# A change to a kernel

A Trainium2 kernel in raw Bass. Each change is traced through the code before it is run; then its result is given, and at the end why.

## The inputs

From the reference program:

~~~python
kernel_name = 'mk_decoder_preln_d2_seqx_r4_004f61'
~~~

The reference program's inputs, by name, type and shape:

~~~text
x: float32 [32, 100, 256]
ctx_768: float32 [32, 361, 192]
mask_BxS2_bk0: bool [32, 361]
mask_1x1xSxS2_bk0: bool [1, 1, 100, 361]
L0_attn_w_qkv: float32 [256, 768]
L0_attn_w_proj: float32 [256, 256]
L0_xattn_ln_x_g: float32 [192]
L0_xattn_ln_x_b: float32 [192]
L0_xattn_ln_l_g: float32 [256]
L0_xattn_ln_l_b: float32 [256]
L0_xattn_qn_g: float32 [64]
L0_xattn_kn_g: float32 [64]
L0_xattn_Wq: float32 [256, 256]
L0_xattn_Wkv: float32 [512, 192]
L0_xattn_Wlkv: float32 [512, 256]
L0_xattn_Wo: float32 [256, 256]
L0_xattn_bo: float32 [256]
L0_ffn_in_proj_w: float32 [768, 256]
L0_ffn_in_proj_b: float32 [768]
L0_ffn_out_proj_w: float32 [256, 256]
L0_ffn_out_proj_b: float32 [256]
L0_ffn_gate_w: float32 [8, 256]
L0_ffn_gate_b: float32 [8]
L0_ffn_expert_w: float32 [8, 256, 256]
L0_ffn_expert_b: float32 [8, 256]
L0_ffn_ln1_w: float32 [256]
L0_ffn_ln1_b: float32 [256]
L0_ffn_ln2_w: float32 [256]
L0_ffn_ln2_b: float32 [256]
L1_attn_wq: float32 [256, 256]
L1_attn_bq: float32 [256]
L1_attn_wk: float32 [256, 256]
L1_attn_bk: float32 [256]
L1_attn_wv: float32 [256, 256]
L1_attn_bv: float32 [256]
L1_attn_wo: float32 [256, 256]
L1_attn_bo: float32 [256]
L1_attn_w1: float32 [16, 256]
L1_attn_b1: float32 [256]
L1_attn_w2: float32 [256, 16]
L1_attn_b2: float32 [16]
L1_attn_hadamard: float32 [8, 8]
L1_attn_rot: float32 [16, 8, 3]
L1_xattn_ln_gamma: float32 [256]
L1_xattn_ln_beta: float32 [256]
L1_xattn_Wq: float32 [256, 1024]
L1_xattn_Wkv: float32 [192, 2048]
L1_xattn_Wo: float32 [1024, 256]
L1_xattn_bo: float32 [256]
L1_ffn_shared_w1: float32 [1024, 256]
L1_ffn_shared_w2: float32 [256, 1024]
L1_ffn_experts_w1: float32 [8, 1024, 256]
L1_ffn_experts_w2: float32 [8, 256, 1024]
L1_ffn_gate_w: float32 [8, 256]
~~~

## The kernel

This version passes the check below. Parts that the changes do not touch are left out, as marked.

~~~python
from contextlib import ExitStack
import numpy as np
import concourse.bass as bass
from concourse import mybir
ALU = mybir.AluOpType
ACT = mybir.ActivationFunctionType
AX = mybir.AxisListType
F32 = mybir.dt.float32
BF16 = mybir.dt.bfloat16
U8 = mybir.dt.uint8
I32 = mybir.dt.int32
B, S, D = 32, 100, 256
P = 128
DC = D // P
CTX, CD = 361, 192
NH, HD = 16, 16
ROWS = 32
RG = P // ROWS
XH, XD = 4, 64
WH, WD = 16, 64
WI = WH * WD
WM = WI // P
NE = 8
HID = 4 * D
HM = HID // P
LANES = 2
PAIRS = B // LANES
BANK = 512
BANKS = 8 // LANES
MASKED = -1e30
CTX_TILES = [(0, P), (P, P), (2 * P, CTX - 2 * P)]
NT = len(CTX_TILES)
CTX_CHUNKS = [(0, P), (P, CD - P)]
QT = NH // RG
# ... lines 35 to 37 left out
def head_at(r, e, c):
    return 2 * RG * c + 2 * r + e
def semaphores(nc, ctx, phase, names):
    return Fields(**{n: ctx.enter_context(nc.semaphore(f"{phase}_{n}")) for n in names.split()})
def buffers(nc, ctx, phase, **shapes):
    return Fields(**{n: ctx.enter_context(nc.sbuf_tensor(f"{phase}_{n}", s, F32)) for n, s in shapes.items()})
def lanes_of(eng, pair):
    return [(lane, eng.snap(pair * LANES + lane), eng.snap(pair * LANES + lane + 1)) for lane in range(LANES)]
# ... lines 46 to 49 left out
def norm_stats(nc, dve, m, lanes, rows):
    for lane, b, n in lanes:
        nc.vector.bn_stats(m.stats[:, lane, :], rows(lane, b)).then_inc(m.done.stats, 1)
    dve.wait_ge(m.done.stats, lanes[-1][2])
    nc.vector.memset(m.hold[:, :], 0.0)
    for lane, b, n in lanes:
        nc.vector.bn_aggr(m.meanvar[:, lane, :], m.stats[:, lane, :]).then_inc(m.done.meanvar, 1)
# ... lines 57 to 64 left out
def turn(nc, g, out, rows, chunks):
    for c in range(chunks):
        last = nc.tensor.transpose(out[:, c * S:(c + 1) * S], rows[:, c * P:(c + 1) * P], g.ident[0:S, 0:S])
    return last
# ... lines 69 to 76 left out
        m1 = norm_of(nc, ctx, name + "_ln")
# ... lines 78 to 86 left out
        bank = lambda lane, k: g.psum[:, lane * BANKS + k, :]
        banks = lambda lane, a, b: g.psum[:, lane * BANKS + a:lane * BANKS + b, :]
# ... lines 89 to 366 left out
    for lane, b, n in lanes:
# ... lines 368 to 372 left out
    for lane, b, n in lanes:
        dve.wait_ge(z.cmp, n)
        nc.vector.tensor_tensor(u.equal[:, lane, :, :], u.equal[:, lane, :, :], g.before[:, :, :], ALU.mult).then_inc(z.ties, 1)
    for lane, b, n in lanes:
        dve.wait_ge(z.ties, n)
        nc.vector.tensor_tensor(u.above[:, lane, :, :], u.above[:, lane, :, :], u.equal[:, lane, :, :], ALU.add).then_inc(z.behind, 1)
    for lane, b, n in lanes:
        dve.wait_ge(z.behind, n)
        nc.vector.reduce_sum(u.rank[:, lane, :], u.above[:, lane, :, :], AX.X).then_inc(z.rank, 1)
def normed_cross_phase(nc, g, w, ctx_in):
    KT = NT + 1
    KEYS = NT * P + S
    PAD = (CTX, NT * P)
    width = [P] * NT + [S]
    with ExitStack() as ctx:
# ... lines 388 to 400 left out
        t.heads, t.headsT = t.y, t.qT
        bias = ctx.enter_context(nc.sbuf_tensor("cross_bias", [B, KEYS], BF16))
        pick = ctx.enter_context(nc.sbuf_tensor("cross_pick", [B, LANES, S], BF16))
        m1, m2 = norm_of(nc, ctx, "cross_ln"), norm_of(nc, ctx, "cross_ln_l")
        bank = lambda lane, k: g.psum[:, lane * BANKS + k, :]
        banks = lambda lane, a, b: g.psum[:, lane * BANKS + a:lane * BANKS + b, :]
# ... lines 407 to 555 left out
        def _(dve):
# ... lines 557 to 562 left out
            with dve.Fori(0, PAIRS) as pair:
# ... lines 564 to 629 left out
                for lane, b, n in lanes:
                    dve.wait_ge(s.rowsum, n)
                    o = bank(lane, 0)[0:S, 0:XH * (XD + 1)].rearrange("s (h d) -> s h d", d=XD + 1)
                    nc.vector.tensor_tensor(t.heads[:, lane, :].rearrange("s (h d) -> s h d", d=XD), o[:, :, 0:XD],
                                            t.rowsum[:, lane, :].unsqueeze(2).broadcast_to([S, XH, XD]), ALU.mult).then_inc(s.heads, 1)
                for lane, b, n in lanes:
                    dve.wait_ge(s.proj_ready, n)
                    nc.vector.tensor_tensor(g.x[:, b, :], g.x[:, b, :], bank(lane, 2)[0:S, 0:D], ALU.add)
TWO_PI_HI = float(np.float32(6.28125))
# ... lines 639 to 664 stand in the diff
            nc.gpsimd.memset(t.sin[:, :, :], 0.0).then_inc(s.filled, 1)
            with pool.Fori(0, PAIRS) as pair:
                for lane, b, n in lanes_of(pool, pair):
                    norm_root(nc, pool, g, m1, lane, n)
# ... lines 669 to 741 stand in the diff
            act.wait_ge(s.angle, 1)
            nc.scalar.activation(t.sin[:, 0:NQ // 2, :], t.angle[:, :, :], ACT.Sin).then_inc(s.sine, 1)
# ... lines 744 to 770 stand in the diff
            nc.vector.tensor_scalar(t.turns[:, :, :], w.rot[:, :, :], 0.25 / np.pi, None, ALU.mult).then_inc(s.turns, 1)
            dve.wait_ge(s.turns, 1)
            nc.vector.tensor_copy(whole[:, :, :], t.turns[:, :, :]).then_inc(s.whole_i, 1)
            dve.wait_ge(s.whole_i, 1)
            nc.vector.tensor_copy(t.turns[:, :, :], whole[:, :, :]).then_inc(s.whole, 1)
            nc.vector.tensor_scalar(t.near[:, :, :], w.rot[:, :, :], 0.5, None, ALU.mult).then_inc(s.whole, 1)
            dve.wait_ge(s.whole, 2)
            nc.vector.scalar_tensor_tensor(t.near[:, :, :], t.turns[:, :, :], -TWO_PI_HI, t.near[:, :, :], ALU.mult, ALU.add).then_inc(s.near, 1)
            dve.wait_ge(s.near, 1)
            nc.vector.scalar_tensor_tensor(t.near[:, :, :], t.turns[:, :, :], -TWO_PI_LO, t.near[:, :, :], ALU.mult, ALU.add).then_inc(s.near, 1)
            dve.wait_ge(s.near, 2)
            nc.vector.tensor_scalar(t.angle[:, :, :], t.near[:, :, :], PI_BELOW, -PI_BELOW, ALU.min, ALU.max).then_inc(s.angle, 1)
            dve.wait_ge(s.angle, 1)
            nc.vector.scalar_tensor_tensor(t.size[:, :, :], t.angle[:, :, :], -1.0, t.angle[:, :, :], ALU.mult, ALU.max).then_inc(s.size, 1)
            dve.wait_ge(s.size, 1)
            nc.vector.tensor_scalar(t.size[:, :, :], t.size[:, :, :], -1.0, float(np.pi / 2), ALU.mult, ALU.add).then_inc(s.size, 1)
            for e in range(2):
# ... lines 788 to 862 stand in the diff
KM = WM
MADE = [("k", 0), ("k", 1), ("k", 2), ("k", 3), ("y", 0), ("k", 4), ("k", 5), ("k", 6), ("k", 7), ("q", 0), ("q", 1)] + [
    ("v", 2 * j + half) for j in range(len(WIDE_TILES)) for half in range(2)]
# ... lines 866 to 868 left out
def wide_cross_phase(nc, g, w, ctxT_in):
    TMAX = WIDE_TILES[0][1]
    with ExitStack() as ctx:
# ... lines 872 to 879 left out
        bias = ctx.enter_context(nc.sbuf_tensor("wide_bias", [S, CTX], BF16))
        m1 = norm_of(nc, ctx, "wide_ln")
        scores = lambda i: g.psum[0:S, i % 2 * ITEM:(i % 2 + 1) * ITEM, 0:CTX]
        turned, out_bank, make_bank = lambda j: g.psum[:, 4 + j, :], g.psum[:, 6, :], g.psum[:, 7, :]
# ... lines 884 to 894 left out
        FIRST = (0, 0, 1, 1)
# ... lines 896 to 913 left out
        def _(pe):
# ... lines 915 to 918 left out
            def make(batch, u):
                lane, b, n, pairs = batch
# ... lines 921 to 943 left out
            def score(batch, i):
                lane, b, n, pairs = batch
# ... lines 946 to 950 left out
                for j in range(ITEM):
                    h = i * ITEM + j
                    rows = slice(WD * (h % 2), WD * (h % 2 + 1))
                    last = nc.tensor.matmul(scores(i)[:, j, :], t.qT[rows, lane, h // 2, :], t.kT[rows, lane, h // 2, :], start=False, stop=True)
                last.then_inc(a[i].scores_ready, 1)
            def heads_out(batch, i):
                lane, b, n, pairs = batch
# ... lines 958 to 1016 left out
        def keep(eng, copy, scaled, batch, u):
            lane, b, n, pairs = batch
            kind, i = MADE[u]
            eng.wait_ge(made[u], n)
            if kind == "y":
                for c in range(DC):
                    last = nc.scalar.activation(t.yT[:, lane, c, :], make_bank[:, c * S:(c + 1) * S], ACT.Identity,
                                                bias=w.ln[:, DC + c:DC + c + 1], scale=w.ln[:, c:c + 1])
# ... lines 1025 to 1028 left out
            else:
                kw, heads = WIDE_TILES[i // 2][1], slice(i % 2 * WH // 2, (i % 2 + 1) * WH // 2)
# ... lines 1031 to 1033 left out
        def _(act):
# ... lines 1035 to 1044 left out
            def run(batch, after):
                lane, b, n, pairs = batch
                for i in range(ITEMS):
                    end = i == ITEMS - 1
                    if not end:
                        weigh(batch, i + 1)
                    elif after:
                        weigh(after, 0)
                    if 2 * i < BETWEEN:
                        keep_by_act(after, 2 * i)
                    elif end:
                        keep_by_act(after, BETWEEN)
                    act.wait_ge(a[i].turned_ready, n)
                    nc.scalar.copy(t.probsT[:, i % 2, 0, :], turned(0)[0:TMAX, 0:NT * S]).then_inc(a[i].probsT_act, 1)
                    if 2 * i < BETWEEN:
                        keep_by_act(after, 2 * i + 1)
                    elif end:
                        keep_by_act(after, BETWEEN + 1)
                keep_by_act(after, BETWEEN + 2)
                act.wait_ge(s.headsT_ready, n)
                nc.scalar.copy(t.headsT[:, lane, 0:4, :], four(turned(0))).then_inc(s.headsT_act, 1)
                keep_by_act(after, BETWEEN + 3)
                keep_by_act(after, BETWEEN + 4)
# ... lines 1068 to 1072 left out
        def _(dve):
# ... lines 1074 to 1086 left out
            def stats(batch):
                norm_stats(nc, dve, m1, [batch[0:3]], lambda lane, b: g.x[:, b, :])
            def apply(batch):
                lane, b, n, pairs = batch
                norm_apply(nc, dve, m1, lane, n, t.y[:, lane, :], g.x[:, b, :], s.y)
# ... lines 1092 to 1094 left out
            def divide(batch, i):
                lane, b, n, pairs = batch
# ... lines 1097 to 1101 left out
            def run(batch, after):
                lane, b, n, pairs = batch
                if after:
                    stats(after)
                for i in range(ITEMS):
                    end = i == ITEMS - 1
                    if not end:
# ... lines 1109 to 1115 stand in the diff
                    elif end:
                        keep_by_dve(after, BETWEEN)
                    dve.wait_ge(a[i].turned_ready, n)
                    nc.vector.tensor_copy(t.probsT[:, i % 2, 1, :], turned(1)[0:TMAX, 0:NT * S]).then_inc(a[i].probsT_dve, 1)
                    if i > 0:
                        divide(batch, i - 1)
                    if 2 * i < BETWEEN:
                        keep_by_dve(after, 2 * i + 1)
                    elif end:
                        keep_by_dve(after, BETWEEN + 1)
                divide(batch, ITEMS - 1)
                keep_by_dve(after, BETWEEN + 2)
                dve.wait_ge(s.headsT_ready, n)
                nc.vector.tensor_copy(t.headsT[:, lane, 4:8, :], four(turned(1))).then_inc(s.headsT_dve, 1)
                keep_by_dve(after, BETWEEN + 3)
                dve.wait_ge(s.proj_ready, n)
                nc.vector.scalar_tensor_tensor(g.x[:, b, :], out_bank[0:S, 0:D], t.any[:, :], g.x[:, b, :], ALU.mult, ALU.add).then_inc(s.added, 1)
                keep_by_dve(after, BETWEEN + 4)
# ... lines 1134 to 1142 left out
UT = UNIT * S
UNITS = B // UNIT
def gate_phase(nc, g, w, f):
    with ExitStack() as ctx:
# ... lines 1147 to 1150 left out
        m1 = norm_of(nc, ctx, "gate_ln")
        bank = lambda lane, k: g.psum[:, lane * BANKS + k, :]
# ... lines 1153 to 1222 left out
def experts_phase(nc, g, w, f, w1_in, w2_in):
    with ExitStack() as ctx:
# ... lines 1225 to 1229 left out
        out_ready, scaled, added = (s.out_ready0, s.out_ready1), (s.scaled0, s.scaled1), (s.added0, s.added1)
# ... lines 1231 to 1282 left out
        def _(pool):
            with pool.Fori(0, EXPERTS // RING) as turn_:
                for k in range(RING):
                    with pool.Fori(0, UPAIRS) as pair:
                        for lane, unit, n in units(pool, turn_, k, pair):
                            for c in range(DC):
                                pool.wait_ge(scaled[c], pool.snap(n + 1))
                                part = f.sum[:, c, bass.ds(unit * UT, UT)]
# ... lines 1291 to 1313 left out
        bank = lambda lane, k: g.psum[:, lane * BANKS + k, :]
# ... lines 1315 to 1350 left out
def decoder(nc, i, out):
    with ExitStack() as ctx:
# ... lines 1353 to 1355 left out
                            before=sb("before", [S, NE, NE]), eps=sb("eps", [P, 1]), neg_half=sb("neg_half", [P, 32]))
        g.psum = ctx.enter_context(nc.psum_tensor("banks", [P, 8, BANK], F32))
# ... lines 1358 to 1368 left out
        with ExitStack() as late, ExitStack() as early:
# ... lines 1370 to 1380 left out
            cross_w = Fields(**{n: weight(early, "cross", "cross_" + n, shape) for n, shape in dict(
                q=[P, DC, D], kv0=[P, 2 * D], kv1=[CD - P, 2 * D], lkv=[P, DC, 2 * D], proj=[P, DC, D], proj_b=[1, D], ln_l=[P, 2 * DC],
                ln_x0=[P, 2], ln_x1=[CD - P, 2], qn_g=[P, 1], kn_g=[P, 1]).items()}, mask=weight(early, "cross", "cross_mask", [B, CTX], U8))
            mix_w = Fields(**{n: weight(early, "mix", "mix_" + n, shape) for n, shape in dict(
# ... lines 1385 to 1392 stand in the diff
            normed_cross_phase(nc, g, cross_w, i["ctx"])
            clear_semaphores(nc)
            causal_phase(nc, g, mix_w, True)
# ... lines 1396 to 1413 left out
def constants():
    f = np.float32
    short = lambda v: (v.astype(f).view(np.uint32) >> 16).astype(np.uint16)
    i = np.arange(S)
    inv = (1.0 / f(10000.0) ** (np.arange(0, HD, 2, dtype=f) / f(HD))).astype(f)
    ang = (i.astype(f)[:, None] * inv[None, :]).astype(f)
# ... lines 1420 to 1431 stand in the diff
    a = {n: np.asarray(v) for n, v in inputs.items()}
    rows = lambda m: np.ascontiguousarray(m.reshape(m.shape[0] // P, P, m.shape[1]).transpose(1, 0, 2))
    cols = lambda v: np.ascontiguousarray(v.reshape(-1, P).T)
    wide = lambda v: np.ascontiguousarray(np.broadcast_to(v, (S, v.shape[-1])))
    arrays = dict(constants(), x=a["x"],
# ... lines 1437 to 1441 left out
        ctx=a["ctx_768"], cross_mask=a["mask_BxS2_bk0"],
        cross_q=rows(a["L0_xattn_Wq"].T), cross_kv0=np.ascontiguousarray(a["L0_xattn_Wkv"].T[0:P]), cross_kv1=np.ascontiguousarray(a["L0_xattn_Wkv"].T[P:CD]),
        cross_lkv=rows(a["L0_xattn_Wlkv"].T), cross_proj=rows(a["L0_xattn_Wo"].T), cross_proj_b=a["L0_xattn_bo"].reshape(1, D),
        cross_ln_l=np.concatenate([cols(a["L0_xattn_ln_l_g"]), cols(a["L0_xattn_ln_l_b"])], 1),
        cross_ln_x0=np.stack([a["L0_xattn_ln_x_g"][0:P], a["L0_xattn_ln_x_b"][0:P]], 1), cross_ln_x1=np.stack([a["L0_xattn_ln_x_g"][P:], a["L0_xattn_ln_x_b"][P:]], 1),
        cross_qn_g=np.tile(a["L0_xattn_qn_g"], P // XD).reshape(P, 1), cross_kn_g=np.tile(a["L0_xattn_kn_g"], P // XD).reshape(P, 1),
# ... lines 1448 to 1456 stand in the diff
        wide_proj_b=a["L1_xattn_bo"].reshape(1, D), wide_ln=np.concatenate([cols(a["L1_xattn_ln_gamma"]), cols(a["L1_xattn_ln_beta"])], 1),
        moe_gate=rows(a["L1_ffn_gate_w"].T),
        moe_w1=np.stack([rows(m.T) for m in [a["L1_ffn_shared_w1"], *a["L1_ffn_experts_w1"]]]),
# ... lines 1460 to 1466 left out
~~~

## The check

Each version is built for the chip and then run in the instruction-level simulator with its race detector on. The run must end, and the outputs must be finite and agree with the reference within bounds. A version can fail by a data race, a semaphore race, a deadlock, NaN or inf, wrong values, a read of memory that it has not written, or a refusal by the build. The simulator fills memory that was never written with NaN and refuses most reads of bytes that still belong to an earlier tile. The race detector takes semaphore waits and drains, with what follows from them, as order. Queue order serves between TensorE's matmuls and transposes, except in the row-tile case below; on another engine it does not order a compute instruction's write after an earlier compute instruction's read, whatever the distance. It also counts as data races, when nothing orders them, two engines on one PSUM bank and 32-partition quadrant, reads included; two matmuls from different row tiles of one tiling mode into one bank and quadrant; and two Pool instructions in which different Q7 cores both read or both write the same 16 partitions, the cores being counted from each operand's start partition. A wait on an engine's compute instruction covers its earlier compute instructions. Most reads of SBUF or PSUM bytes last written under another tensor's name are refused, padding included.

## Change 1, to the kernel above

~~~diff
--- before.py
+++ after.py
@@ -639,26 +639,48 @@
 TWO_PI_LO = float(2 * np.pi - 6.28125)
 PI_BELOW = float(np.nextafter(np.float32(np.pi), np.float32(0)))
 NQ = 8
+ROTATED = NH // RG
+SETS = 2
+GROUPS = [(lane, part) for part in (1, 0) for lane in range(LANES)]
+VROWS = 32
 def rotation_phase(nc, g, w):
-    ROUNDS = 8
+    STEPS = len(GROUPS) * RG
     with ExitStack() as ctx:
-        s = semaphores(nc, ctx, "rot", "filled folded_ready folded turns whole_i whole near angle size cosine sine k_bias y yT_ready yT qkv_ready q kv "
-                       "vectors_ready vectors turned mixed_im mixed squares norms kT_ready kmax kmin spread_in spread_ready ends inverse ratios ratio mean_ready heads "
-                       "headsT_ready headsT proj_ready")
-        h_ready = [ctx.enter_context(nc.semaphore(f"rot_tanh_in_ready{k}")) for k in range(ROUNDS)]
-        h_done = [ctx.enter_context(nc.semaphore(f"rot_tanh{k}")) for k in range(ROUNDS)]
-        VW = 2 * NQ
-        t = buffers(nc, ctx, "rot", y=[S, LANES, D], yT=[P, LANES, DC, S], q=[P, LANES, 2, 2 * DC * S], v=[S, LANES, D],
-                    h=[P, LANES, 2, DC, 2, QT * S], w2=[P, DC, VW], b2=[S, VW], k_bias=[P, 2, DC], cos=[S, PAIRS, NH], sin=[S, PAIRS, NH],
-                    turns=[S, 4, NH], near=[S, 4, NH], angle=[S, 4, NH], size=[S, 4, NH],
-                    vec=[S, LANES, 2, NH, VW], by_cos=[S, LANES, 2, NH, NQ], by_sin=[S, LANES, 2, NH, NQ], mixed=[S, LANES, 2, NH, NQ],
-                    norms=[S, LANES, 2, NH], ends=[NH, LANES, 2], spread=[NH, LANES, 2, NH], span=[S, LANES, 2, NH],
-                    ratios=[S, LANES, 2, NH], inverse=[S, LANES, 2, NH], ratio=[S, LANES, NH], heads=[S, LANES, D], headsT=[P, LANES, DC, S])
-        whole = ctx.enter_context(nc.sbuf_tensor("rot_whole", [S, 4, NH], I32))
+        s = semaphores(nc, ctx, "rot", "filled folded_ready folded turns whole_i whole near angle size cosine sine k_bias y yT_ready yT mean_ready mean "
+                       "k_norms_ready k_norms kT_ready kmin spread_in spread_ready ends q_norms_ready span inverse ratios ratio heads headsT_ready headsT "
+                       "proj_ready added")
+        each = lambda name, count: [ctx.enter_context(nc.semaphore(f"rot_{name}{k}")) for k in range(count)]
+        qk_ready, q_kept, k_kept, v_ready, v_kept = (each(n, LANES) for n in ("qk_ready", "q_kept", "k_kept", "v_ready", "v_kept"))
+        h_ready, h_done = each("tanh_in_ready", STEPS), each("tanh", STEPS)
+        vectors_ready, turned, mixed_ready, squares = (each(n, len(GROUPS)) for n in ("vectors_ready", "turned", "mixed_ready", "squares"))
+        t = buffers(nc, ctx, "rot", y=[S, LANES, D], yT=[P, LANES, DC, S], q=[P, SETS, LANES, 2, QT * S], v=[S, LANES, D],
+                    h=[P, 2, DC, QT * S], w2=[P, DC, VROWS], b2=[P, 1], k_bias=[P, 2, DC], cos=[P, PAIRS, ROTATED], sin=[P, PAIRS, ROTATED],
+                    turns=[P, 4, ROTATED], near=[P, 4, ROTATED], angle=[P, 4, ROTATED], size=[P, 4, ROTATED],
+                    by_cos=[P, LANES, 2, QT * S], by_sin=[P, LANES, 2, QT * S], squares=[VROWS, LANES, 2, QT * S],
+                    k_norms=[S, LANES, NH], k_ends=[NH, 2 * LANES], spread=[NH, 2 * LANES, NH], ends=[S, 2, LANES * NH], span=[S, 2, LANES * NH],
+                    inverse=[S, 2, LANES * NH], ratios=[S, 2, LANES * NH], ratio=[S, LANES, NH], mean=[S, LANES, D], heads=[S, LANES, D],
+                    headsT=[P, LANES, DC, S])
+        whole = ctx.enter_context(nc.sbuf_tensor("rot_whole", [P, 4, ROTATED], I32))
         m1 = norm_of(nc, ctx, "rot_ln")
-        bank = lambda lane, k: g.psum[:, lane * BANKS + k, :]
-        banks = lambda lane, a, b: g.psum[:, lane * BANKS + a:lane * BANKS + b, :]
+        tanh_in = lambda k, m: g.psum[:, k % 2 * DC + m, 0:QT * S]
+        vec = lambda group: g.psum[:, 4 + group % 2, :]
+        make, side = g.psum[:, 6, :], g.psum[:, 7, :]
+        by_lane = lambda ps: ps[0:S, :].rearrange("s (l d) -> s l d", l=LANES)
+        by_chunk = lambda ps: ps[:, 0:LANES * DC * S].rearrange("p (l c s) -> p l c s", l=LANES, c=DC)
         block = ctx.enter_context(nc.Block())
+        def pair_of(eng, pair):
+            fixed = isinstance(pair, int)
+            at = (lambda e: e) if fixed else eng.snap
+            return pair, at(pair + 1), [(lane, at(pair * LANES + lane), at(pair * LANES + lane + 1)) for lane in range(LANES)]
+        def pairs(eng, run):
+            with eng.Fori(0, PAIRS // SETS - 1) as two:
+                some = [(k % SETS, *pair_of(eng, eng.snap(two * SETS + k))) for k in range(SETS + 1)]
+                for k in range(SETS):
+                    run(some[k], some[k + 1])
+            ends = [(k % SETS, *pair_of(eng, PAIRS - SETS + k)) for k in range(SETS)]
+            run(ends[0], ends[1])
+            run(ends[1], None)
+        FIRST = (0, *pair_of(None, 0))
         @block.gpsimd
         def _(pool):
             nc.gpsimd.memset(t.cos[:, :, :], 1.0).then_inc(s.filled, 1)
@@ -669,73 +691,132 @@
         @block.tensor
         def _(pe):
             pe.wait_ge(g.loaded.rot, g.total.rot)
-            for part in range(2):
+            for c in range(DC):
+                nc.tensor.matmul(make[:, c * VROWS:(c + 1) * VROWS], w.w2T[:, c * P:(c + 1) * P], w.hadamard[:, 0:VROWS], start=True, stop=True)
+            nc.tensor.matmul(side[:, 0:1], w.hadamard[:, :], w.b2[:, :], start=True, stop=True).then_inc(s.folded_ready, 1)
+            pe.wait_ge(s.folded, 1)
+            def make_rows(pr):
+                pe.wait_ge(s.y, pr[3][-1][2])
+                for lane in range(LANES):
+                    last = turn(nc, g, make[:, lane * DC * S:], t.y[:, lane, :], DC)
+                last.then_inc(s.yT_ready, 1)
+            def make_qk(pr, lane):
+                if lane == 0:
+                    pe.wait_ge(s.yT, pr[2])
+                else:
+                    pe.wait_ge(q_kept[lane - 1], pr[2])
+                    pe.wait_ge(k_kept[lane - 1], pr[2])
+                for m in range(2 * DC):
+                    for c in range(DC):
+                        last = nc.tensor.matmul(make[:, m * S:(m + 1) * S], w.qkv[:, c, m * P:(m + 1) * P], t.yT[:, lane, c, :], start=(c == 0), stop=(c == DC - 1))
+                last.then_inc(qk_ready[lane], 1)
+            def make_v(pr, lane):
+                if lane == 0:
+                    pe.wait_ge(q_kept[LANES - 1], pr[2])
+                    pe.wait_ge(k_kept[LANES - 1], pr[2])
+                else:
+                    pe.wait_ge(v_kept[lane - 1], pr[2])
                 for c in range(DC):
-                    at = c * VW + part * NQ
-                    nc.tensor.matmul(bank(0, 0)[:, at:at + NQ], w.w2T[:, part, c * P:(c + 1) * P], w.hadamard[:, :], start=True, stop=True)
-                last = nc.tensor.matmul(bank(0, 1)[0:S, part * NQ:(part + 1) * NQ], w.b2[:, part, :], w.hadamard[:, :], start=True, stop=True)
-            last.then_inc(s.folded_ready, 1)
-            pe.wait_ge(s.folded, 1)
-            with pe.Fori(0, PAIRS) as pair:
-                lanes = lanes_of(pe, pair)
-                for lane, b, n in lanes:
-                    pe.wait_ge(s.y, n)
-                    turn(nc, g, bank(lane, 0), t.y[:, lane, :], DC).then_inc(s.yT_ready, 1)
-                for lane, b, n in lanes:
-                    pe.wait_ge(s.yT, n)
-                    for m in range(2 * DC):
-                        for c in range(DC):
-                            nc.tensor.matmul(bank(lane, 1 if m < DC else 3)[:, m % DC * S:(m % DC + 1) * S], w.qkv[:, c, m * P:(m + 1) * P],
-                                             t.yT[:, lane, c, :], start=(c == 0), stop=(c == DC - 1))
+                    nc.tensor.matmul(make[0:S, 0:D], t.yT[:, lane, c, :], w.qkv[:, c, 2 * D:3 * D], start=(c == 0), stop=False)
+                nc.tensor.matmul(make[0:S, 0:D], g.ones[0:1, 0:S], w.v_b[:, :], start=False, stop=True).then_inc(v_ready[lane], 1)
+            def mean(pr):
+                pe.wait_ge(v_kept[LANES - 1], pr[2])
+                last = nc.tensor.matmul(make[0:S, :], w.uniform[:, :], t.v[:, :, :].rearrange("s l d -> s (l d)"), start=True, stop=True)
+                last.then_inc(s.mean_ready, 1)
+            def first_layer(pr, k):
+                group, r = k // RG, k % RG
+                lane, part = GROUPS[group]
+                if r == 0:
+                    pe.wait_ge((k_kept if part else q_kept)[lane], pr[2])
+                rows = slice(ROWS * r, ROWS * (r + 1))
+                for m in range(DC):
+                    last = nc.tensor.matmul(tanh_in(k, m), w.w1[rows, m * P:(m + 1) * P], t.q[rows, pr[0], lane, part, :], start=True, stop=True)
+                last.then_inc(h_ready[k], 1)
+            def last_layer(pr, k):
+                group, r = k // RG, k % RG
+                if r == 0 and group >= 2:
+                    pe.wait_ge(turned[group - 2], pr[2])
+                pe.wait_ge(h_done[k], pr[2])
+                for m in range(DC):
+                    last = nc.tensor.matmul(vec(group)[VROWS * r:VROWS * (r + 1), 0:QT * S], t.w2[:, m, :], t.h[:, k % 2, m, :], start=(m == 0), stop=(m == DC - 1))
+                if r == RG - 1:
+                    last.then_inc(vectors_ready[group], 1)
+            def mix(pr, group, bank):
+                lane, part = GROUPS[group]
+                if lane == 0:
+                    pe.wait_ge(turned[group], pr[2])
+                    pe.wait_ge(turned[group + 1], pr[2])
+                nc.tensor.matmul(bank[0:VROWS, 0:QT * S], w.real[:, :], t.by_cos[:, lane, part, :], start=True, stop=False)
+                nc.tensor.matmul(bank[0:VROWS, 0:QT * S], w.imag[:, :], t.by_sin[:, 1 - lane, part, :], start=False, stop=True).then_inc(mixed_ready[group], 1)
+            def norms(pr, part, ready):
+                for lane in range(LANES):
+                    pe.wait_ge(squares[GROUPS.index((lane, part))], pr[2])
+                for lane in range(LANES):
+                    for j in range(ROTATED):
+                        at = (lane * ROTATED + j) * RG
+                        last = nc.tensor.matmul(side[0:S, at:at + RG], t.squares[:, lane, part, j * S:(j + 1) * S], w.sum8[:, :], start=True, stop=True)
+                last.then_inc(ready, 1)
+            def run(pr, after):
+                n = pr[2]
+                for k in range(STEPS):
+                    if k < STEPS - 1:
+                        first_layer(pr, k + 1)
+                    elif after:
+                        first_layer(after, 0)
+                    if k == 0:
+                        mean(pr)
+                    elif k == 2 and after:
+                        pe.wait_ge(s.mean, n)
+                        make_rows(after)
+                    elif k == 4 and after:
+                        make_qk(after, 0)
+                    elif k == 11:
+                        norms(pr, 1, s.k_norms_ready)
+                    elif k == 12:
+                        pe.wait_ge(s.k_norms, n)
+                        for lane in range(LANES):
+                            last = nc.tensor.transpose(side[0:NH, lane * S:(lane + 1) * S], t.k_norms[:, lane, :], g.ident[0:S, 0:S])
+                        last.then_inc(s.kT_ready, 1)
+                    last_layer(pr, k)
+                    if k == 8:
+                        mix(pr, 0, side)
+                    elif k == 9:
+                        pe.wait_ge(squares[0], n)
+                        mix(pr, 1, side)
+                    elif k == 13:
+                        pe.wait_ge(s.spread_in, n)
+                        nc.tensor.matmul(side[0:S, 0:2 * LANES * NH], g.ones[0:NH, 0:S], t.spread[:, :, :].rearrange("h a b -> h (a b)"),
+                                         start=True, stop=True).then_inc(s.spread_ready, 1)
+                if after:
+                    make_qk(after, 1)
+                mix(pr, 2, vec(2))
+                mix(pr, 3, vec(3))
+                if after:
+                    make_v(after, 0)
+                pe.wait_ge(s.ends, n)
+                norms(pr, 0, s.q_norms_ready)
+                if after:
+                    make_v(after, 1)
+                pe.wait_ge(s.heads, n)
+                for lane in range(LANES):
+                    last = turn(nc, g, vec(0)[:, lane * DC * S:], t.heads[:, lane, :], DC)
+                last.then_inc(s.headsT_ready, 1)
+                pe.wait_ge(s.headsT, n)
+                for lane in range(LANES):
+                    rows = by_lane(vec(1))[:, lane, :]
                     for c in range(DC):
-                        nc.tensor.matmul(bank(lane, 2)[0:S, 0:D], t.yT[:, lane, c, :], w.qkv[:, c, 2 * D:3 * D], start=(c == 0), stop=False)
-                    nc.tensor.matmul(bank(lane, 2)[0:S, 0:D], g.ones[0:1, 0:S], w.v_b[:, :], start=False, stop=True).then_inc(s.qkv_ready, 1)
-                def last_layer(lane, n, k):
-                    part, half = k // 4, k // 2 % 2
-                    pe.wait_ge(h_done[k], n)
-                    for j in range(2):
-                        for e in range(2):
-                            for c in range(DC):
-                                at, o = (e * DC + c) * S, (part * NH + head_at(2 * half + j, e, c)) * VW
-                                for m in range(DC):
-                                    last = nc.tensor.matmul(bank(lane, 3)[0:S, o:o + VW], t.h[:, lane, k // 2 % 2, m, j, at:at + S], t.w2[:, m, :],
-                                                            start=(m == 0), stop=(m == DC - 1))
-                    return last
-                for k in range(ROUNDS):
-                    part, half, m = k // 4, k // 2 % 2, k % 2
-                    for lane, b, n in lanes:
-                        if k == 0:
-                            pe.wait_ge(s.q, n)
-                            pe.wait_ge(s.kv, n)
-                        else:
-                            pe.wait_ge(h_done[k - 1], n)
-                        for j in range(2):
-                            r = 2 * half + j
-                            rows = slice(ROWS * r, ROWS * (r + 1))
-                            last = nc.tensor.matmul(bank(lane, j)[:, 0:QT * S], w.w1[rows, m * P:(m + 1) * P], t.q[rows, lane, part, :], start=True, stop=True)
-                        last.then_inc(h_ready[k], 1)
-                    if k % 2 == 0 and k:
-                        for lane, b, n in lanes:
-                            last_layer(lane, n, k - 1)
-                for lane, b, n in lanes:
-                    last_layer(lane, n, ROUNDS - 1).then_inc(s.vectors_ready, 1)
-                for lane, b, n in lanes:
-                    nc.tensor.matmul(bank(lane, 2)[0:S, 0:D], w.uniform[:, :], t.v[:, lane, :], start=True, stop=True).then_inc(s.mean_ready, 1)
-                for lane, b, n in lanes:
-                    pe.wait_ge(s.norms, n)
-                    nc.tensor.transpose(bank(lane, 0)[0:NH, 0:S], t.norms[:, lane, 1, :], g.ident[0:S, 0:S]).then_inc(s.kT_ready, 1)
-                for lane, b, n in lanes:
-                    pe.wait_ge(s.spread_in, n)
-                    nc.tensor.matmul(bank(lane, 1)[0:S, 0:2 * NH], g.ones[0:NH, 0:S], t.spread[:, lane, :, :].rearrange("h a b -> h (a b)"),
-                                     start=True, stop=True).then_inc(s.spread_ready, 1)
-                for lane, b, n in lanes:
-                    pe.wait_ge(s.heads, n)
-                    turn(nc, g, bank(lane, 1), t.heads[:, lane, :], DC).then_inc(s.headsT_ready, 1)
-                for lane, b, n in lanes:
-                    pe.wait_ge(s.headsT, n)
-                    for c in range(DC):
-                        nc.tensor.matmul(bank(lane, 2)[0:S, 0:D], t.headsT[:, lane, c, :], w.proj[:, c, :], start=(c == 0), stop=False)
-                    nc.tensor.matmul(bank(lane, 2)[0:S, 0:D], g.ones[0:1, 0:S], w.proj_b[:, :], start=False, stop=True).then_inc(s.proj_ready, 1)
+                        nc.tensor.matmul(rows, t.headsT[:, lane, c, :], w.proj[:, c, :], start=(c == 0), stop=False)
+                    last = nc.tensor.matmul(rows, g.ones[0:1, 0:S], w.proj_b[:, :], start=False, stop=True)
+                last.then_inc(s.proj_ready, 1)
+                if after:
+                    pe.wait_ge(s.added, n)
+            make_rows(FIRST)
+            for lane in range(LANES):
+                make_qk(FIRST, lane)
+            for lane in range(LANES):
+                make_v(FIRST, lane)
+            first_layer(FIRST, 0)
+            pairs(pe, run)
         @block.scalar
         def _(act):
             act.wait_ge(s.filled, 2)
@@ -744,27 +825,63 @@
             act.wait_ge(s.size, 2)
             nc.scalar.activation(t.cos[:, 0:NQ // 2, :], t.size[:, :, :], ACT.Sin).then_inc(s.cosine, 1)
             act.wait_ge(s.k_bias, 1)
-            with act.Fori(0, PAIRS) as pair:
-                lanes = lanes_of(act, pair)
-                for lane, b, n in lanes:
-                    act.wait_ge(s.yT_ready, n)
-                    nc.scalar.copy(t.yT[:, lane, :, :], bank(lane, 0)[:, 0:DC * S].rearrange("p (c s) -> p c s", s=S)).then_inc(s.yT, 1)
-                for lane, b, n in lanes:
-                    act.wait_ge(s.qkv_ready, n)
-                    for e in range(2):
-                        for c in range(DC):
-                            at = (e * DC + c) * S
-                            nc.scalar.activation(t.q[:, lane, 1, at:at + S], bank(lane, 3)[:, c * S:(c + 1) * S], ACT.Identity,
-                                                 bias=t.k_bias[:, e, c:c + 1], scale=w.half[:, e:e + 1])
-                    nc.scalar.copy(t.v[:, lane, :], bank(lane, 2)[0:S, 0:D]).then_inc(s.kv, 1)
-                for k in range(ROUNDS):
-                    for lane, b, n in lanes:
-                        act.wait_ge(h_ready[k], n)
-                        nc.scalar.activation(t.h[:, lane, k // 2 % 2, k % 2, :, :], banks(lane, 0, 2)[:, :, 0:QT * S], ACT.Tanh,
-                                             bias=w.b1[:, k % 2:k % 2 + 1]).then_inc(h_done[k], 1)
-                for lane, b, n in lanes:
-                    act.wait_ge(s.headsT_ready, n)
-                    nc.scalar.copy(t.headsT[:, lane, :, :], bank(lane, 1)[:, 0:DC * S].rearrange("p (c s) -> p c s", s=S)).then_inc(s.headsT, 1)
+            def keep_rows(pr):
+                act.wait_ge(s.yT_ready, pr[2])
+                nc.scalar.copy(t.yT[:, :, :, :], by_chunk(make)).then_inc(s.yT, 1)
+            def keep_k(pr, lane):
+                act.wait_ge(q_kept[lane], pr[2])
+                for e in range(2):
+                    for c in range(DC):
+                        at = (e * DC + c) * S
+                        last = nc.scalar.activation(t.q[:, pr[0], lane, 1, at:at + S], make[:, (DC + c) * S:(DC + c + 1) * S], ACT.Identity,
+                                                    bias=t.k_bias[:, e, c:c + 1], scale=w.half[:, e:e + 1])
+                last.then_inc(k_kept[lane], 1)
+            def keep_v(pr, lane):
+                act.wait_ge(v_ready[lane], pr[2])
+                nc.scalar.copy(t.v[:, lane, :], make[0:S, 0:D]).then_inc(v_kept[lane], 1)
+            def tanh(pr, k):
+                act.wait_ge(h_ready[k], pr[2])
+                for m in range(DC):
+                    last = nc.scalar.activation(t.h[:, k % 2, m, :], tanh_in(k, m), ACT.Tanh, bias=w.b1[:, m:m + 1])
+                last.then_inc(h_done[k], 1)
+            def square(pr, group, bank):
+                lane, part = GROUPS[group]
+                act.wait_ge(mixed_ready[group], pr[2])
+                nc.scalar.activation(t.squares[:, lane, part, :], bank[0:VROWS, 0:QT * S], ACT.Square).then_inc(squares[group], 1)
+            def run(pr, after):
+                n = pr[2]
+                for k in range(STEPS):
+                    if k < STEPS - 1:
+                        tanh(pr, k + 1)
+                    elif after:
+                        tanh(after, 0)
+                    if k == 0:
+                        act.wait_ge(s.mean_ready, n)
+                        nc.scalar.copy(t.mean[:, :, :], by_lane(make)).then_inc(s.mean, 1)
+                    elif k == 2 and after:
+                        keep_rows(after)
+                    elif k == 4 and after:
+                        keep_k(after, 0)
+                    elif k == 8:
+                        square(pr, 0, side)
+                    elif k == 9:
+                        square(pr, 1, side)
+                if after:
+                    keep_k(after, 1)
+                square(pr, 2, vec(2))
+                square(pr, 3, vec(3))
+                if after:
+                    keep_v(after, 0)
+                    keep_v(after, 1)
+                act.wait_ge(s.headsT_ready, n)
+                nc.scalar.copy(t.headsT[:, :, :, :], by_chunk(vec(0))).then_inc(s.headsT, 1)
+            keep_rows(FIRST)
+            for lane in range(LANES):
+                keep_k(FIRST, lane)
+            for lane in range(LANES):
+                keep_v(FIRST, lane)
+            tanh(FIRST, 0)
+            pairs(act, run)
         @block.vector
         def _(dve):
             dve.wait_ge(g.loaded.rot, g.total.rot)
@@ -788,75 +905,83 @@
                 last = nc.vector.tensor_scalar(t.k_bias[:, e, :], w.qk_b[:, DC:2 * DC], w.half[:, e:e + 1], None, ALU.mult)
             last.then_inc(s.k_bias, 1)
             dve.wait_ge(s.folded_ready, 1)
-            nc.vector.tensor_copy(t.w2[:, :, :], bank(0, 0)[:, 0:DC * VW].rearrange("p (c v) -> p c v", v=VW))
-            nc.vector.tensor_copy(t.b2[:, :], bank(0, 1)[0:S, 0:VW]).then_inc(s.folded, 1)
+            nc.vector.tensor_copy(t.w2[:, :, :], make[:, 0:DC * VROWS].rearrange("p (c v) -> p c v", v=VROWS))
+            nc.vector.tensor_copy(t.b2[:, :], side[:, 0:1]).then_inc(s.folded, 1)
             dve.wait_ge(s.folded, 1)
             dve.wait_ge(s.sine, 1)
             dve.wait_ge(s.cosine, 1)
-            with dve.Fori(0, PAIRS) as pair:
-                lanes = lanes_of(dve, pair)
-                both = lanes[-1][2]
-                norm_stats(nc, dve, m1, lanes, lambda lane, b: g.x[:, b, :])
-                for lane, b, n in lanes:
+            def stats(pr):
+                norm_stats(nc, dve, m1, pr[3], lambda lane, b: g.x[:, b, :])
+            def apply(pr):
+                for lane, b, n in pr[3]:
                     norm_apply(nc, dve, m1, lane, n, t.y[:, lane, :], g.x[:, b, :], s.y)
-                for lane, b, n in lanes:
-                    dve.wait_ge(s.qkv_ready, n)
-                    for e in range(2):
-                        for c in range(DC):
-                            at = (e * DC + c) * S
-                            last = nc.vector.tensor_scalar(t.q[:, lane, 0, at:at + S], bank(lane, 1)[:, c * S:(c + 1) * S], w.qk_b[:, c:c + 1],
-                                                           w.half[:, e:e + 1], ALU.add, ALU.mult)
-                    last.then_inc(s.q, 1)
-                for lane, b, n in lanes:
-                    dve.wait_ge(s.vectors_ready, n)
-                    nc.vector.tensor_tensor(t.vec[:, lane, :, :, :].rearrange("s a h v -> s (a h) v"), bank(lane, 3)[0:S, :].rearrange("s (i v) -> s i v", v=VW),
-                                            t.b2[:, :].unsqueeze(1).broadcast_to([S, 2 * NH, VW]), ALU.add).then_inc(s.vectors, 1)
-                for lane, b, n in lanes:
-                    dve.wait_ge(s.vectors, both)
-                    for part in range(2):
-                        turn_by = lambda table: table[:, pair, :].unsqueeze(2).broadcast_to([S, NH, NQ])
-                        nc.vector.tensor_tensor(t.by_cos[:, lane, part, :, :], t.vec[:, lane, part, :, 0:NQ], turn_by(t.cos), ALU.mult)
-                        last = nc.vector.tensor_tensor(t.by_sin[:, lane, part, :, :], t.vec[:, 1 - lane, part, :, NQ:VW], turn_by(t.sin), ALU.mult)
-                    last.then_inc(s.turned, 1)
-                for lane, b, n in lanes:
-                    dve.wait_ge(s.turned, n)
-                    nc.vector.tensor_tensor(t.mixed[:, lane, :, :, :], t.by_cos[:, lane, :, :, :], t.by_sin[:, lane, :, :, :], ALU.add).then_inc(s.mixed, 1)
-                for lane, b, n in lanes:
-                    dve.wait_ge(s.mixed, n)
-                    nc.vector.tensor_tensor(t.by_cos[:, lane, :, :, :], t.mixed[:, lane, :, :, :], t.mixed[:, lane, :, :, :], ALU.mult).then_inc(s.squares, 1)
-                for lane, b, n in lanes:
-                    dve.wait_ge(s.squares, n)
-                    nc.vector.reduce_sum(t.norms[:, lane, :, :], t.by_cos[:, lane, :, :, :], AX.X).then_inc(s.norms, 1)
-                for lane, b, n in lanes:
-                    dve.wait_ge(s.kT_ready, n)
-                    nc.vector.reduce_max(t.ends[:, lane, 0:1], bank(lane, 0)[0:NH, 0:S], AX.X)
-                    nc.vector.tensor_reduce(t.ends[:, lane, 1:2], bank(lane, 0)[0:NH, 0:S], AX.X, ALU.min).then_inc(s.kmin, 1)
-                for lane, b, n in lanes:
-                    dve.wait_ge(s.kmin, n)
-                    for k in range(2):
-                        last = nc.vector.tensor_scalar(t.spread[:, lane, k, :], g.ident[0:NH, 0:NH], t.ends[:, lane, k:k + 1], None, ALU.mult)
-                    last.then_inc(s.spread_in, 1)
-                for lane, b, n in lanes:
-                    dve.wait_ge(s.spread_ready, n)
-                    nc.vector.tensor_tensor(t.span[:, lane, :, :], bank(lane, 1)[0:S, 0:2 * NH].rearrange("s (k h) -> s k h", h=NH),
-                                            t.norms[:, lane, 0, :].unsqueeze(1).broadcast_to([S, 2, NH]), ALU.mult).then_inc(s.ends, 1)
-                for lane, b, n in lanes:
-                    dve.wait_ge(s.ends, n)
-                    nc.vector.reciprocal(t.inverse[:, lane, :, :], t.span[:, lane, :, :]).then_inc(s.inverse, 1)
-                for lane, b, n in lanes:
-                    dve.wait_ge(s.inverse, n)
-                    nc.vector.tensor_tensor(t.ratios[:, lane, :, :], t.span[:, lane, :, :], t.inverse[:, lane, :, :], ALU.mult).then_inc(s.ratios, 1)
-                for lane, b, n in lanes:
-                    dve.wait_ge(s.ratios, n)
-                    nc.vector.tensor_tensor(t.ratio[:, lane, :], t.ratios[:, lane, 0, :], t.ratios[:, lane, 1, :], ALU.mult).then_inc(s.ratio, 1)
-                for lane, b, n in lanes:
-                    dve.wait_ge(s.ratio, n)
-                    dve.wait_ge(s.mean_ready, n)
-                    nc.vector.tensor_tensor(t.heads[:, lane, :].rearrange("s (h d) -> s h d", d=HD), bank(lane, 2)[0:S, 0:D].rearrange("s (h d) -> s h d", d=HD),
-                                            t.ratio[:, lane, :].unsqueeze(2).broadcast_to([S, NH, HD]), ALU.mult).then_inc(s.heads, 1)
-                for lane, b, n in lanes:
-                    dve.wait_ge(s.proj_ready, n)
-                    nc.vector.tensor_tensor(g.x[:, b, :], g.x[:, b, :], bank(lane, 2)[0:S, 0:D], ALU.add)
+            def keep_q(pr, lane):
+                dve.wait_ge(qk_ready[lane], pr[2])
+                for e in range(2):
+                    for c in range(DC):
+                        at = (e * DC + c) * S
+                        last = nc.vector.tensor_scalar(t.q[:, pr[0], lane, 0, at:at + S], make[:, c * S:(c + 1) * S], w.qk_b[:, c:c + 1],
+                                                       w.half[:, e:e + 1], ALU.add, ALU.mult)
+                last.then_inc(q_kept[lane], 1)
+            def turn_by(pr, group):
+                lane, part = GROUPS[group]
+                rows = vec(group)[:, 0:QT * S].rearrange("p (j s) -> p j s", s=S)
+                dve.wait_ge(vectors_ready[group], pr[2])
+                for table, out in ((t.cos, t.by_cos), (t.sin, t.by_sin)):
+                    last = nc.vector.scalar_tensor_tensor(out[:, lane, part, :].rearrange("p (j s) -> p j s", s=S), rows, t.b2[:, :],
+                                                          table[:, pr[1], :].unsqueeze(2).broadcast_to([P, ROTATED, S]), ALU.add, ALU.mult)
+                last.then_inc(turned[group], 1)
+            def run(pr, after):
+                n = pr[2]
+                if after:
+                    stats(after)
+                    apply(after)
+                for k in range(STEPS):
+                    if k == 4 and after:
+                        keep_q(after, 0)
+                    elif k == 11:
+                        dve.wait_ge(s.k_norms_ready, n)
+                        nc.vector.tensor_copy(t.k_norms[:, :, :].rearrange("s l h -> s (l h)"), side[0:S, 0:LANES * NH]).then_inc(s.k_norms, 1)
+                    if k % RG == RG - 1:
+                        turn_by(pr, k // RG)
+                    if k == 12:
+                        dve.wait_ge(s.kT_ready, n)
+                        kT = side[0:NH, 0:LANES * S].rearrange("h (l s) -> h l s", s=S)
+                        nc.vector.reduce_max(t.k_ends[:, 0:LANES], kT, AX.X)
+                        nc.vector.tensor_reduce(t.k_ends[:, LANES:2 * LANES], kT, AX.X, ALU.min).then_inc(s.kmin, 1)
+                        dve.wait_ge(s.kmin, n)
+                        nc.vector.tensor_tensor(t.spread[:, :, :], g.ident[0:NH, 0:NH].unsqueeze(1).broadcast_to([NH, 2 * LANES, NH]),
+                                                t.k_ends[:, :].unsqueeze(2).broadcast_to([NH, 2 * LANES, NH]), ALU.mult).then_inc(s.spread_in, 1)
+                    elif k == 13:
+                        dve.wait_ge(s.spread_ready, n)
+                        nc.vector.tensor_copy(t.ends[:, :, :].rearrange("s k h -> s (k h)"), side[0:S, 0:2 * LANES * NH]).then_inc(s.ends, 1)
+                if after:
+                    keep_q(after, 1)
+                dve.wait_ge(s.q_norms_ready, n)
+                nc.vector.tensor_tensor(t.span[:, :, :], side[0:S, 0:LANES * NH].unsqueeze(1).broadcast_to([S, 2, LANES * NH]), t.ends[:, :, :],
+                                        ALU.mult).then_inc(s.span, 1)
+                dve.wait_ge(s.span, n)
+                nc.vector.reciprocal(t.inverse[:, :, :], t.span[:, :, :]).then_inc(s.inverse, 1)
+                dve.wait_ge(s.inverse, n)
+                nc.vector.tensor_tensor(t.ratios[:, :, :], t.span[:, :, :], t.inverse[:, :, :], ALU.mult).then_inc(s.ratios, 1)
+                dve.wait_ge(s.ratios, n)
+                for lane in range(LANES):
+                    least, most = (t.ratios[:, k, lane * NH:(lane + 1) * NH].rearrange("s (e c r) -> s e c r", e=2, c=DC) for k in range(2))
+                    last = nc.vector.tensor_tensor(t.ratio[:, lane, :].rearrange("s (c r e) -> s e c r", c=DC, e=2), least, most, ALU.mult)
+                last.then_inc(s.ratio, 1)
+                dve.wait_ge(s.ratio, n)
+                dve.wait_ge(s.mean, n)
+                nc.vector.tensor_tensor(t.heads[:, :, :].rearrange("s l (h d) -> s (l h) d", d=HD), t.mean[:, :, :].rearrange("s l (h d) -> s (l h) d", d=HD),
+                                        t.ratio[:, :, :].rearrange("s l h -> s (l h)").unsqueeze(2).broadcast_to([S, LANES * NH, HD]), ALU.mult).then_inc(s.heads, 1)
+                dve.wait_ge(s.proj_ready, n)
+                for lane, b, nb in pr[3]:
+                    last = nc.vector.tensor_tensor(g.x[:, b, :], g.x[:, b, :], by_lane(vec(1))[:, lane, :], ALU.add)
+                last.then_inc(s.added, 1)
+            stats(FIRST)
+            apply(FIRST)
+            for lane in range(LANES):
+                keep_q(FIRST, lane)
+            pairs(dve, run)
 WIDE_TILES = [(0, 121), (121, 120), (241, 120)]
 ITEM = 2
 ITEMS = WH // ITEM
@@ -1109,7 +1234,7 @@
                         peak(batch, i + 1)
                     elif after:
                         peak(after, 0)
-                    if i == 0 and after:
+                    if i == 1 and after:
                         apply(after)
                     if 2 * i < BETWEEN:
                         keep_by_dve(after, 2 * i)
@@ -1385,8 +1510,9 @@
                 qkv=[P, DC, 3 * D], in_b=[P, 3 * DC], proj=[P, DC, D], proj_b=[1, D], gate=[P, DC, NE], gate_b=[1, NE], expert=[P, DC, NE * D],
                 expert_b=[NE, D], ln1_w=[S, D], ln1_b=[S, D], ln2_w=[S, D], ln2_b=[S, D], cos=[S, D], sin=[S, D]).items()})
             rot_w = Fields(**{n: weight(early, "rot", "rot_" + n, shape) for n, shape in dict(
-                qkv=[P, DC, 3 * D], qk_b=[P, 2 * DC], v_b=[1, D], proj=[P, DC, D], proj_b=[1, D], w1=[P, D], b1=[P, DC], w2T=[NQ, 2, D],
-                b2=[NQ, 2, S], hadamard=[NQ, NQ], rot=[S, 4, NH], half=[P, 2], uniform=[S, S]).items()})
+                qkv=[P, DC, 3 * D], qk_b=[P, 2 * DC], v_b=[1, D], proj=[P, DC, D], proj_b=[1, D], w1=[P, D], b1=[P, DC], w2T=[2 * NQ, D],
+                b2=[2 * NQ, 1], hadamard=[2 * NQ, RG * VROWS], rot=[P, 4, ROTATED], half=[P, 2], uniform=[S, S],
+                real=[P, VROWS], imag=[P, VROWS], sum8=[VROWS, RG]).items()})
             g.loads += wide_loads
             causal_phase(nc, g, self_w, False)
             clear_semaphores(nc)
@@ -1420,12 +1546,20 @@
     cos, sin = np.cos(ang).astype(f), np.sin(ang).astype(f)
     half = (np.arange(P)[:, None] // HD % 2 == np.arange(2)[None, :]).astype(f)
     e = np.arange(NE)
+    row, of = np.arange(P)[:, None], np.arange(VROWS)[None, :]
+    part_of = lambda part: ((row // VROWS == of // NQ) & (row % VROWS == part * NQ + of % NQ)).astype(f)
     return dict(
         ident=np.eye(P, dtype=f), ident_b=short(np.eye(P, dtype=f)),
         causal=short(np.tile(np.where(i[None, :] > i[:, None], f(MASKED), f(0)), (1, QT))),
-        half_scaled=half * f(HD ** -0.5), rot_half=half, rot_uniform=np.full((S, S), 1.0 / S, f), ones=np.ones((NH, P), f),
+        half_scaled=half * f(HD ** -0.5), rot_half=half, rot_real=part_of(0), rot_imag=part_of(1),
+        rot_sum8=(np.arange(VROWS)[:, None] // NQ == np.arange(RG)[None, :]).astype(f), rot_uniform=np.full((S, S), 1.0 / S, f), ones=np.ones((NH, P), f),
         before=np.broadcast_to((e[None, :] < e[:, None]).astype(f), (S, NE, NE)).copy(),
         mix_cos=np.tile(np.repeat(cos, 2, axis=1), (1, NH)), mix_sin=np.tile(np.stack([-sin, sin], -1).reshape(S, HD), (1, NH)))
+def two_blocks(m):
+    out = np.zeros((2 * NQ, RG, VROWS), m.dtype)
+    for part in range(2):
+        out[part * NQ:(part + 1) * NQ, :, part * NQ:(part + 1) * NQ] = m[:, None, :]
+    return out.reshape(2 * NQ, RG * VROWS)
 def kernel(**inputs):
     import concourse.bacc as bacc
     from concourse.bass_utils import run_bass_kernel_spmd
@@ -1448,9 +1582,9 @@
         rot_qkv=rows(np.concatenate([a["L1_attn_wq"], a["L1_attn_wk"], a["L1_attn_wv"]], 1)),
         rot_qk_b=np.concatenate([cols(a["L1_attn_bq"]), cols(a["L1_attn_bk"])], 1), rot_v_b=a["L1_attn_bv"].reshape(1, D),
         rot_proj=rows(a["L1_attn_wo"]), rot_proj_b=a["L1_attn_bo"].reshape(1, D), rot_w1=np.tile(a["L1_attn_w1"], (P // HD, 1)),
-        rot_b1=cols(a["L1_attn_b1"]), rot_w2T=np.ascontiguousarray(a["L1_attn_w2"].T.reshape(2, NQ, D).transpose(1, 0, 2)),
-        rot_b2=np.ascontiguousarray(np.broadcast_to(a["L1_attn_b2"].reshape(2, NQ).T[:, :, None], (NQ, 2, S))), rot_hadamard=a["L1_attn_hadamard"],
-        rot_rot=np.ascontiguousarray(np.broadcast_to(a["L1_attn_rot"][:, :NQ // 2, 0].T, (S, NQ // 2, NH))),
+        rot_b1=cols(a["L1_attn_b1"]), rot_w2T=a["L1_attn_w2"].T,
+        rot_b2=a["L1_attn_b2"].reshape(2 * NQ, 1), rot_hadamard=two_blocks(a["L1_attn_hadamard"]),
+        rot_rot=np.repeat(a["L1_attn_rot"][:, :NQ // 2, 0][[[head_at(r, e, c) for e in range(2) for c in range(DC)] for r in range(RG)]].transpose(0, 2, 1), ROWS, axis=0),
         ctxT=np.ascontiguousarray(a["ctx_768"].transpose(2, 0, 1)), wide_mask=a["mask_1x1xSxS2_bk0"].reshape(S, CTX),
         wide_q=rows(a["L1_xattn_Wq"]), wide_k0=a["L1_xattn_Wkv"][0:P, 0:WI], wide_k1=a["L1_xattn_Wkv"][P:CD, 0:WI],
         wide_v0=a["L1_xattn_Wkv"][0:P, WI:], wide_v1=a["L1_xattn_Wkv"][P:CD, WI:], wide_proj=rows(a["L1_xattn_Wo"]),
~~~

### Trace

1. Hunks in order.
 - Rotation setup: new semaphores and buffers. `tanh_in` takes banks 0-3, `vec` 4-5, `make` 6, `side` 7. A `pairs` driver overlaps pair n with n+1.
 - TensorE, ScalarE and VectorE bodies are rewritten.
 - Wide phase: `apply(after)` moves from i == 0 to i == 1.
 - Weights and constants: `w2T`, `b2`, `hadamard`, `rot` are reshaped; `real`, `imag`, `sum8` are added; `two_blocks` is new.

2. Loop trips. `Fori(0, PAIRS // SETS - 1)` gives 7 trips. `some` holds pairs 2·two to 2·two+2 with sets 0, 1, 0. The first trip runs (0,1),(1,2); the last runs (12,13),(13,14). Then come (14,15) and (15,None). Each pair runs once, and `pr[2]` is pair+1, matching one increment per pair; `s.y` gets two, matching `pr[3][-1][2]` = 2·pair+2.

3. Can `first_layer` overwrite `tanh_in` before it is read? Round k+1 is issued in step k and reuses the banks of k-1. `last_layer(k-1)` had already waited `h_done[k-1]`. At k=15, `first_layer(after, 0)` takes banks 0-1, last read by tanh 14, waited for in step 14. The same wait separates different row tiles (32r) that meet in one bank. For `t.h[:, k % 2]`, tanh(k+1) waits `h_ready[k+1]`, incremented after `last_layer(k-1)` in TensorE order, so matmul reads precede the write.

4. Banks 4-5. Each group fills four quadrants `32r:32r+32` by column tile, with `start` at m == 0 per quadrant. Group 2 waits `turned[0]`, group 3 `turned[1]`. `mix(pr, 2, vec(2))` waits `turned[2]` and `turned[3]`. `turn(... vec(0)...)` follows `norms(pr, 0, ...)`, which waited `squares[2]` and `squares[3]`. The next pair's group 0 follows `pe.wait_ge(s.added, n)`, after the VectorE read of bank 5, and `s.headsT` covers bank 4.

5. Bank 6 over one run: mean waits `v_kept[1]`; rows of the next pair wait `s.mean`; `make_qk(after,0)` waits `s.yT`; `make_qk(after,1)` waits `q_kept[0]` and `k_kept[0]`; `make_v(0)` waits the lane-1 pair; `make_v(1)` waits `v_kept[0]`. Could ScalarE and VectorE read the bank together? `keep_k` begins with `act.wait_ge(q_kept[lane], pr[2])`, so they take turns.

6. Bank 7: mix 0, square 0, `pe.wait_ge(squares[0], n)`, mix 1, square 1, then norms waits both squares. Transposes wait `s.k_norms`, the spread waits `s.spread_in` (after both reductions), and query norms wait `s.ends`. The next pair's mix 0 follows `s.heads`, which comes after the span read. Every reuse has a wait.

7. Deadlock trial, middle pair. Step 0: TensorE issues round 1, then mean; ScalarE does tanh 1, then the mean copy. Step 2: make_rows needs `s.y`; VectorE runs `apply(after)` at run start without needing this run's TensorE work. Step 4: make_qk precedes VectorE's `keep_q(after, 0)` and ScalarE's keep_k. Step 8: mix 0 needs `turned[1]` from VectorE step 7, fed by `last_layer(7)`. Step 11: norms come before `last_layer(11)`; VectorE copies norms before turning group 2. Step 13: `spread_in` comes from VectorE step 12. Tail: make_qk(1), mixes, make_v(0); ScalarE keep_k(1), squares, keep_v. Query norms need only the squares, and make_v(1) needs keep_v(0). No cycle appears.

8. SBUF write-after-read. `t.q` has two sets, and the write for pair n+1 waits `qk_ready(n+1)`, after pair n-1's matmuls. `t.y` is rewritten after `keep_q` waited the current pair's `qk_ready`, which lies behind its transposes. `by_cos` is rewritten after the next `vectors_ready`; `squares` after the next `mixed_ready`; `t.mean` after `mean_ready`, behind `s.heads`. On VectorE alone, where queue order is insufficient: `k_ends` has `spread_ready`, `ends` has `s.span`, `span` and `inverse` have `s.ratios`, `ratios` has `s.ratio`, `ratio` has `proj_ready`. Norm statistics are reused only after the intervening `qk_ready` wait. The lines of `norm_apply` are left out.

9. Values. `hadamard` repeats a 32-column block: columns 0-7 part 0, 8-15 part 1, the rest zero. So `w2` is fully written, `b2` fills 128 rows, and no `vec` row is unwritten. `real` and `imag` select rows 32r+q and 32r+8+q into 8r+q; lane's cosine half meets `by_sin[:, 1 - lane, ...]`, as the removed code paired them. `sum8` gives column order (e c r). The ratio output is viewed as `s (c r e) -> s e c r`, matching head 8c+2r+e. The `rot` index is 4×4, transposed to (r, pair, ec), repeated to 128 rows: [128,4,4]. Key ends are max for both lanes, then min, agreeing with `ends` as (k, lane·16+h).

10. Operand legality. `scalar_tensor_tensor` and the span product each have one PSUM tensor input. PSUM writes come only from TensorE, widths 400 or 512 at most. The ratio view has three free dimensions, and the Trainium skill's page on DVE scalar operands gives the tensor_tensor layout three 3-D patterns. The new row-group start partitions are 0, 32, 64, 96.

11. PSUM bits. Would one lane's `start=True` in the projection harm the other? The lane-0 sum is complete; the Trainium skill's PSUM page says the flag clears bits, not data. Sequential query/key blocks and norms close likewise.

12. Space. The new rotation buffers total about 52 KB per partition, against about 56 KB before, as `h` shrank from 25600 to 6400 bytes and `q` doubled to 12800. Semaphores number 34 + 10 + 32 + 16 = 92 plus the norm's. Six snapped values for each of three pairs is the one unproved resource; its limit is not printed.

13. Wide move. `apply(after)` now precedes `keep_by_dve(after, 2)`, while "y" is unit 4. Its TensorE order is left out, but unit 3 is kept after apply, and the producer still precedes unit 4's keep.

14. Rotation setup. ScalarE waits `s.filled` at 2 before the sine, and VectorE waits sine and cosine, so pairs from 4 on read Pool's fills.

15. No fault was found. The riskiest new access is bank 5 reuse by the next pair's vectors beside the residual read, closed by `pe.wait_ge(s.added, n)`. The forecast is a pass, with remaining doubt in registers and the left-out wide order.

Verdict before the run: it passes the check (chance of passing: 80 in 100).

### Result

The version passed the check.

## Why change 1 passed

A near version failed with a data race:

~~~text
PsumBankConflict: PSUM bank conflict (core 0): Activation READ(banks) and the earlier DVE READ(banks) both use PSUM bank 6, partitions 0-31, and nothing orders them: the earlier instruction is DVE instruction #2827 and engine Activation is only synchronized with DVE instructions through #2823.
[cut]
~~~

From that version to this one:

~~~diff
--- before.py
+++ after.py
@@ -752,4 +752,5 @@
                 for lane in range(LANES):
                     pe.wait_ge(squares[GROUPS.index((lane, part))], pr[2])
+                for lane in range(LANES):
                     for j in range(ROTATED):
                         at = (lane * ROTATED + j) * RG
@@ -829,5 +830,5 @@
                 nc.scalar.copy(t.yT[:, :, :, :], by_chunk(make)).then_inc(s.yT, 1)
             def keep_k(pr, lane):
-                act.wait_ge(qk_ready[lane], pr[2])
+                act.wait_ge(q_kept[lane], pr[2])
                 for e in range(2):
                     for c in range(DC):
~~~

Bank 6 (`make`) is where the near version broke. `make_qk` puts one lane's query and key columns there, then ScalarE's `keep_k` and VectorE's `keep_q` both read the bank. `keep_q` waits `qk_ready[lane]`. In this version `keep_k` waits `q_kept[lane]`, incremented by the last `keep_q` instruction, so ScalarE reads only after VectorE has finished. TensorE refills only after `q_kept` and `k_kept`, so VectorE's next read cannot meet ScalarE's.

The near version had `act.wait_ge(qk_ready[lane], pr[2])` in `keep_k`: both engines were released by the same matmul and could read together. The message names this kind of pair, `Activation READ(banks)` and `DVE READ(banks)`, bank 6, partitions 0-31, with nothing ordering them. Of the lines that differ, only the `keep_k` wait can order a ScalarE read of bank 6 after a VectorE read, so the pair is the `keep_k` activation and a `keep_q` instruction. The other hunk moves TensorE's waits on both `squares` ahead of the `side` matmuls, which is bank 7 and not the fault reported.

The columns are disjoint (`c * S` against `(DC + c) * S`), which does not help. The deciding rule is that two engines must not use one bank and 32-partition quadrant unordered, reads included. The message applies it, and the Trainium skill's PSUM page agrees: ScalarE-read with VectorE-read was measured to raise a collision on trn2, disjoint columns included. This kernel on a chip: not run.

The trace in hindsight. The forecast was right. Step 5 decided it: it asked whether ScalarE and VectorE read bank 6 together and closed it with `act.wait_ge(q_kept[lane], pr[2])`, the line the near version lacked. Step 6's "norms waits both squares" covers the other line that differs.

Step 7 is false in "Query norms need only the squares": `pe.wait_ge(s.ends, n)` stands before `norms(pr, 0, s.q_norms_ready)`, as step 6 itself says. VectorE increments `s.ends` at its step 13, so no cycle follows.

Recounted and right: 7 trips, 92 semaphores, 52452 bytes against 56544.

Step 8's claim on norm statistics and step 13's wide order rest partly on left-out lines. The pass settles the register doubt for the build and the wide order for the simulator.

To carry over. When a change packs two engines' operands into one PSUM bank and 32-partition quadrant, check that the second reader waits on the first reader's completion and not only on the matmul, even where both only read and their columns are disjoint.
